# A change to a kernel

A Trainium2 kernel in raw Bass. Each change is traced through the code before it is run; then its result is given, and at the end why.

## The inputs

From the reference program:

~~~python
kernel_name = 'mk_sandwich_d1_jaxref_r4_9cf318'
~~~

The reference program's inputs, by name, type and shape:

~~~text
L0_attn_x: float32 [4, 1024, 256]
L0_attn_ln_w: float32 [256]
L0_attn_ln_b: float32 [256]
L0_attn_uv_w: float32 [1152, 256]
L0_attn_uv_b: float32 [1152]
L0_attn_gamma: float32 [2, 128]
L0_attn_beta: float32 [2, 128]
L0_attn_w: float32 [255]
L0_attn_o_w: float32 [256, 512]
L0_attn_o_b: float32 [256]
L0_ffn_ln_g: float32 [256]
L0_ffn_ln_b: float32 [256]
L0_ffn_attn_w: float32 [256, 256]
L0_ffn_attn_b: float32 [256]
L0_ffn_gate_w: float32 [256, 8]
L0_ffn_w1: float32 [8, 256, 1024]
L0_ffn_b1: float32 [8, 1024]
L0_ffn_w2: float32 [8, 1024, 256]
L0_ffn_b2: float32 [8, 256]
L0_ffn_next_w: float32 [256, 256]
L0_ffn_next_b: float32 [256]
~~~

## The kernel

This version passes the check below. Parts that the changes do not touch are left out, as marked.

~~~python
import concourse.bass as bass
from concourse import mybir
from contextlib import ExitStack
import numpy as np
f32 = mybir.dt.float32
f32r = mybir.dt.float32r
ACT = mybir.ActivationFunctionType
ALU = mybir.AluOpType
P = 128
B, T, H = 4, 1024, 256
KH = H // P
E = 512
# ... lines 13 to 15 left out
HALF = 512
NH = T // HALF
TT = T // P
TH = HALF // P
NX = 8
DFF = 1024
KF = DFF // P
EPS = 1e-5
BW = 2 * T - P
# ... lines 25 to 28 left out
C_UVB, C_LNW, C_LNB, C_GQ, C_GK, C_BQ, C_BK, C_GQS, C_GKS, C_BQS, C_BKS, C_FG, C_FB, C_AB, C_END = (
# ... lines 30 to 32 left out
def product(nc, out, w_hi, w_lo, x_hi, x_lo, start, stop):
    nc.tensor.matmul(out, w_lo, x_hi, start=start, stop=False)
    nc.tensor.matmul(out, w_hi, x_lo, start=False, stop=False)
    return nc.tensor.matmul(out, w_hi, x_hi, start=False, stop=stop)
# ... lines 37 to 40 left out
    for sem, value in waits:
        eng.wait_ge(sem, value)
def program(nc, x, uvw, ow, w, cols, vbias, obias, cos, sin, w1, w2, aw, nw, b1, b2, nbias, out):
# ... lines 44 to 47 left out
    with ctx:
        def sb(name, shape, dt=f32):
            return ctx.enter_context(nc.sbuf_tensor(name, shape, dt))
        def sem(name):
            return ctx.enter_context(nc.semaphore(name))
        ow_hi, ow_lo = sb("ow_hi", [P, KE, H], f32r), sb("ow_lo", [P, KE, H], f32r)
        bias = sb("bias", [P, BW])
# ... lines 55 to 57 left out
        ident = sb("ident", [P, P])
        mhalf, eps, zero = sb("mhalf", [P, TT, 1]), sb("eps", [P, TT, 1]), sb("zero", [P, TT, 1])
# ... lines 60 to 67 left out
        b1c, b2c = sb("b1c", [P, NX * KF]), sb("b2c", [P, NX * KH])
        xraw6, xmv = sb("xraw6", [P, TH, 6]), sb("xmv", [P, TH, 2])
        graw6, gmv = sb("graw6", [P, TH, 6]), sb("gmv", [P, TH, 2])
# ... lines 71 to 73 left out
        g1, g2 = sb("g1", [P, TH, 1]), sb("g2", [P, TH, 1])
# ... lines 75 to 77 left out
        xin = sb("xin", [P, TT, H])
        xhat = sb("xhat", [P, TH, H])
        stage = sb("stage", [P, 2, HALF])
        base, swap = sb("base", [P, HALF]), sb("swap", [P, HALF])
        tq, tqs, tk, tks = (sb(n, [P, HALF]) for n in ("tq", "tqs", "tk", "tks"))
# ... lines 83 to 90 left out
        kn_hi, kn_lo = sb("kn_hi", [P, KR, HALF], f32r), sb("kn_lo", [P, KR, HALF], f32r)
        kt = sb("kt", [P, 2, HALF])
        u = sb("u", [P, KE, T])
        end = nc.sbuf_base
        def region(start, stop, *tensors):
            placed, start = [], -(-start // 32) * 32
            for name, shape, dt in tensors:
                placed.append(nc.alloc_sbuf_tensor_at(name, shape, dt, offset=start))
                start += 4 * int(np.prod(shape[1:]))
            assert start <= stop, (tensors[0], start, stop)
            return placed
# ... lines 102 to 104 left out
        (aw_raw, aw_hi, aw_lo, w1_raw, w1_hi, w1_lo,
# ... lines 106 to 108 left out
         xr,
         nb_row, ratio_row) = region(
            projecting, scoring,
            ("aw_raw", [P, KH, H], f32), ("aw_hi", [P, KH, H], f32r), ("aw_lo", [P, KH, H], f32r),
            ("w1_raw", [P, KH, DFF], f32), ("w1_hi", [P, KH, DFF], f32r), ("w1_lo", [P, KH, DFF], f32r),
            ("xf", [P, TH, H], f32), ("l5", [P, TH, H], f32),
            ("xa", [P, KH, HALF], f32), ("l5T", [P, KH, HALF], f32),
            ("l5_hi", [P, KH, HALF], f32r), ("l5_lo", [P, KH, HALF], f32r),
            ("xa_hi", [P, KH, HALF], f32r), ("xa_lo", [P, KH, HALF], f32r),
            ("xr", [P, TH, H], f32), ("nb_row", [P, 2, H], f32), ("ratio_row", [P, HALF], f32))
        w2_raw, nw_raw, nw_hi, nw_lo = region(
# ... lines 120 to 131 stand in the diff
        def turn_bank(e, k):
            return M[k]
        def attn_bank(e, d):
            return M[d] if is_first(e) else M[KH + d]
        def before(e, f):
# ... lines 137 to 139 left out
        ow_raw = o32[:, :, :].rearrange("p e t -> p (e t)")[:, 0:KE * H].rearrange("p (k n) -> p k n", k=KE)
# ... lines 141 to 230 left out
        acc_read = sem("acc_read")
# ... lines 232 to 245 left out
        nb_loaded = sem("nb_loaded")
# ... lines 247 to 257 left out
        xr_loaded = sem("xr_loaded")
# ... lines 259 to 263 left out
        g2_ready = sem("g2_ready")
        gn_ready = sem("gn_ready")
# ... lines 266 to 282 left out
        y_staged = sem("y_staged")
        y_ready = sem("y_ready")
        next_done = sem("next_done")
        g_biased = sem("g_biased")
        g_ready = sem("g_ready")
# ... lines 288 to 293 stand in the diff
        def _(sp):
            uvw_v = uvw.rearrange("(k p) n -> p k n", p=P)
            sp.dma_start(xin[:, 0:2, :], xh_v[0, 0, :, 0:2, :]).then_inc(x0_loaded, 16)
            sp.dma_start(xin[:, 2:TH, :], xh_v[0, 0, :, 2:TH, :]).then_inc(x2_loaded, 16)
            sp.dma_start(uvw_raw[:, :, 2 * E:], uvw_v[:, :, 2 * E:]).then_inc(uvw_b_loaded, 16)
# ... lines 299 to 306 left out
            sp.dma_start(bias[:, SKEW0:SKEW1],
# ... lines 308 to 311 left out
            sp.dma_start(b2c[:, :], b2).then_inc(b_loaded, 16)
# ... lines 313 to 343 left out
            def load_residual(e):
                sp.wait_ge(out_stored, 32 * e)
                for m in range(2):
                    sp.dma_start(xr[:, 2 * m:2 * m + 2, :], xe_v[m, e]).then_inc(xr_loaded, 16)
            def store(e):
                sp.wait_ge(out_ready, e + 1)
                for m in range(2):
                    sp.dma_start(out_v[m, e], xr[:, 2 * m:2 * m + 2, :]).then_inc(out_stored, 16)
# ... lines 352 to 364 left out
            for r in range(2):
                sp.dma_start(nb_row[:, r, :], nbias.partition_broadcast(P)).then_inc(nb_loaded, 16)
# ... lines 367 to 398 left out
                load_ratio(e + 2)
            load_w1(NX - 1)
            load_w2(NX - 1)
            store(NX - 3)
            load_residual(NX - 2)
# ... lines 404 to 410 stand in the diff
        def _(pool):
            nc.gpsimd.memset(ident[:, :], 0.0).then_inc(ident_steps, 1)
            nc.gpsimd.memset(eps[:, :, :], EPS)
            nc.gpsimd.memset(zero[:, :, :], 0.0)
            nc.gpsimd.memset(mhalf[:, :, :], -0.5).then_inc(mhalf_set, 1)
            pool.wait_ge(ident_steps, 1)
            nc.gpsimd.affine_select(out=ident[:, :], in_=ident[:, :], compare_op=ALU.not_equal, fill=1.0,
                                    base=0, pattern=[[-1, P]], channel_multiplier=1).then_inc(ident_steps, 1)
            pool.wait_ge(mhalf_set, 1)
            def normalise(c, h):
# ... lines 421 to 424 left out
                ts = slice(h * TH, (h + 1) * TH)
                var = mv[:, ts, 1:2]
                nc.gpsimd.tensor_tensor(ve[:, ts, :], var, eps[:, ts, :], ALU.add).then_inc(ln_steps, 1)
                nc.gpsimd.tensor_tensor(nm[:, ts, :], zero[:, ts, :], mv[:, ts, 0:1], ALU.subtract)
                pool.wait_ge(ln_steps, n + 1)
                nc.gpsimd.tensor_tensor(vv[:, ts, :], ve[:, ts, :], eps[:, ts, :], ALU.mult).then_inc(ln_steps, 1)
                pool.wait_ge(ln_steps, n + 2)
                nc.gpsimd.tensor_tensor(vv[:, ts, :], vv[:, ts, :], var, ALU.add).then_inc(ln_steps, 1)
                pool.wait_ge(ln_steps, n + 3)
                nc.gpsimd.tensor_tensor(rr[:, ts, :], vv[:, ts, :], mhalf[:, ts, :], ALU.pow).then_inc(ln_steps, 1)
                pool.wait_ge(ln_steps, n + 4)
                nc.gpsimd.tensor_tensor(nmrr[:, ts, :], nm[:, ts, :], rr[:, ts, :], ALU.mult).then_inc(rr_ready, 1)
            def normalise_once(c, h):
                ts = slice(h * TH, (h + 1) * TH)
                nc.gpsimd.tensor_tensor(r1[:, ts, :], ve[:, ts, :], mhalf[:, ts, :], ALU.pow).then_inc(r1_steps, 1)
                pool.wait_ge(r1_steps, 2 * c + h - 1)
                nc.gpsimd.tensor_tensor(nmr[:, ts, :], nm[:, ts, :], r1[:, ts, :], ALU.mult).then_inc(r1_ready, 1)
            def first_rate(c):
                ts = slice(*chunk_tiles[c])
                pool.wait_ge(first_vv, c + 1)
                nc.gpsimd.tensor_tensor(rr[:, ts, :], vv[:, ts, :], mhalf[:, ts, :], ALU.pow).then_inc(first_rr, 1)
            def first_shortcut_rates():
                pool.wait_ge(first_mv, 3)
                nc.gpsimd.tensor_tensor(ve[:, :, :], mv[:, :, 1:2], eps[:, :, :], ALU.add).then_inc(first_steps, 1)
                nc.gpsimd.tensor_tensor(nm[:, :, :], zero[:, :, :], mv[:, :, 0:1], ALU.subtract)
                pool.wait_ge(first_steps, 1)
                nc.gpsimd.tensor_tensor(r1[:, :, :], ve[:, :, :], mhalf[:, :, :], ALU.pow).then_inc(first_steps, 1)
                pool.wait_ge(first_steps, 2)
                nc.gpsimd.tensor_tensor(nmr[:, :, :], nm[:, :, :], r1[:, :, :], ALU.mult).then_inc(r1_ready, 2)
# ... lines 454 to 476 left out
            def rope_k_affine(c, h):
# ... lines 478 to 480 left out
                nc.gpsimd.tensor_scalar(tk[:, :], base[:, :], col[:, C_GK:C_GK + 1], col[:, C_BK:C_BK + 1],
                                        ALU.mult, ALU.add).then_inc(rope_k_steps, 1)
                nc.gpsimd.tensor_scalar(tks[:, :], swap[:, :], col[:, C_GKS:C_GKS + 1], col[:, C_BKS:C_BKS + 1],
                                        ALU.mult, ALU.add).then_inc(base_read_k, 1)
            def rope_k(c, h):
# ... lines 486 to 488 left out
                nc.gpsimd.tensor_tensor(tk[:, :], tk[:, :], cosT[:, cs], ALU.mult).then_inc(rope_k_steps, 1)
                pool.wait_ge(base_read_k, 2 * c + h + 1)
                nc.gpsimd.tensor_tensor(tks[:, :], tks[:, :], sinT[:, cs], ALU.mult).then_inc(rope_k_steps, 1)
                pool.wait_ge(rope_k_steps, n + 3)
                nc.gpsimd.tensor_tensor(tk[:, :], tk[:, :], tks[:, :], ALU.add).then_inc(k_staged, 1)
# ... lines 494 to 498 left out
            def rates(b, h):
                pool.wait_ge(astats_ready, 2 * b + h + 1)
                n = 2 * (2 * b + h)
                nc.gpsimd.tensor_tensor(ave[:, :, :], amv[:, :, 1:2], eps[:, 0:TH, :], ALU.add).then_inc(fin_steps, 1)
                pool.wait_ge(fin_steps, n + 1)
                nc.gpsimd.tensor_tensor(anm[:, :, :], zero[:, 0:TH, :], amv[:, :, 0:1], ALU.subtract)
                nc.gpsimd.tensor_tensor(ar[:, :, :], ave[:, :, :], mhalf[:, 0:TH, :], ALU.pow).then_inc(fin_steps, 1)
                pool.wait_ge(fin_steps, n + 2)
                nc.gpsimd.tensor_tensor(anmr[:, :, :], anm[:, :, :], ar[:, :, :], ALU.mult).then_inc(ar_ready, 1)
# ... lines 508 to 545 left out
            def factors(e):
# ... lines 547 to 551 left out
                nc.gpsimd.tensor_tensor(e1[:, :, :], var, eps[:, 0:TH, :], ALU.add).then_inc(eln_steps, 1)
# ... lines 553 to 555 left out
                nc.gpsimd.tensor_tensor(e3[:, :, :], e1[:, :, :], eps[:, 0:TH, :], ALU.mult).then_inc(eln_steps, 1)
                pool.wait_ge(eln_steps, n + 3)
                nc.gpsimd.tensor_tensor(e3[:, :, :], e3[:, :, :], var, ALU.add).then_inc(eln_steps, 1)
                pool.wait_ge(eln_steps, n + 4)
                nc.gpsimd.tensor_tensor(e4[:, :, :], e3[:, :, :], mhalf[:, 0:TH, :], ALU.pow).then_inc(eln_steps, 1)
                nc.gpsimd.tensor_tensor(e2[:, :, :], e1[:, :, :], mhalf[:, 0:TH, :], ALU.pow).then_inc(eln_steps, 1)
                pool.wait_ge(eln_steps, n + 6)
                nc.gpsimd.tensor_tensor(e6[:, :, :], e5[:, :, :], e4[:, :, :], ALU.mult).then_inc(e4_ready, 1)
                nc.gpsimd.tensor_tensor(e7[:, :, :], e3[:, :, :], e4[:, :, :], ALU.mult).then_inc(eln_steps, 1)
                pool.wait_ge(eln_steps, n + 7)
                nc.gpsimd.tensor_tensor(ratio[:, :, :], e7[:, :, :], e2[:, :, :], ALU.mult).then_inc(ratio_ready, 1)
            def result_rate(e):
                pool.wait_ge(gstats_ready, e + 1)
                n = e
                nc.gpsimd.tensor_tensor(g1[:, :, :], gmv[:, :, 1:2], eps[:, 0:TH, :], ALU.add).then_inc(gfin_steps, 1)
                pool.wait_ge(gfin_steps, n + 1)
                nc.gpsimd.tensor_tensor(g2[:, :, :], g1[:, :, :], mhalf[:, 0:TH, :], ALU.pow).then_inc(g2_ready, 1)
            def result(e):
                pool.wait_ge(gn_ready, e + 1)
                pool.wait_ge(xr_loaded, 32 * (e + 1))
                nc.gpsimd.tensor_tensor(xr[:, :, :], xr[:, :, :], g[:, :, :], ALU.add).then_inc(out_ready, 1)
            def w2_low(e, q):
                ks = slice(q * WQ2, (q + 1) * WQ2)
                pool.wait_ge(w2_hi_ready, NQ * e + q + 1)
                nc.gpsimd.tensor_tensor(w2_lo[:, ks, :], w2_raw[:, ks, :], w2_hi[:, ks, :].bitcast(f32),
                                        ALU.subtract).then_inc(w2_ready, 1)
            def expert(e, first, last, ahead):
                if first:
# ... lines 584 to 587 left out
                if first:
                    rates(B - 1, 1)
                w2_low(e, 3)
                if not first:
# ... lines 592 to 594 left out
                if first:
# ... lines 596 to 604 left out
            nc.gpsimd.tensor_tensor(uvw_lo[:, 1, E:2 * E], uvw_raw[:, 1, E:2 * E], uvw_hi[:, 1, E:2 * E].bitcast(f32),
                                    ALU.subtract).then_inc(uvw_v_split, 1)
# ... lines 607 to 609 left out
            nc.gpsimd.tensor_tensor(uvw_lo[:, :, 0:E], uvw_raw[:, :, 0:E], uvw_hi[:, :, 0:E].bitcast(f32),
                                    ALU.subtract).then_inc(uvw_u_split, 1)
# ... lines 612 to 619 left out
                stage2(b, True)
                stage1(b + 1)
            stage2(B - 1, False)
            expert(0, True, False, True)
            expert(1, False, False, True)
            with pool.Fori(2, NX - 2) as e:
# ... lines 626 to 636 stand in the diff
            act.dma_start(uvw_raw[:, :, E:2 * E], uvw.rearrange("(k p) n -> p k n", p=P)[:, :, E:2 * E]
                          ).then_inc(uvw_v_loaded, 16)
            act.dma_start(vb_row[:, :], vbias.partition_broadcast(P)).then_inc(vb_loaded, 16)
            act.dma_start(wrow[:, :], w.partition_broadcast(P)).then_inc(w_loaded, 16)
            def xn(c, m):
# ... lines 642 to 649 left out
                nc.scalar.activation(xn_hi[:, k, h * HALF:(h + 1) * HALF], W[2 + m % 2][:, :], ACT.Identity,
                                     bias=shift, scale=gain)
                nc.scalar.activation(stage[:, m % 2, :], W[2 + m % 2][:, :], ACT.Identity,
                                     bias=shift, scale=gain).then_inc(xn_staged, 1)
            def o_high(b, h, e):
                act.wait_ge(acc_read, 8 * b + KE * h + e + 1)
                act.wait_ge(proj_done, 4 * b + 2 * h)
                nc.scalar.activation(o_hi[:, e, :], o32[:, e, :], ACT.Copy).then_inc(o_hi_ready, 1)
            def hat(c, h):
                act.wait_ge(rr_ready, 2 * c + h - 1)
                act.wait_ge(tr_done, 4 * c + 2 * h)
                for t in range(TH):
                    g = h * TH + t
                    last = nc.scalar.activation(xhat[:, t, :], xin[:, g, :], ACT.Identity, bias=nmrr[:, g, :],
                                                scale=rr[:, g, :])
                last.then_inc(xhat_ready, 1)
            def first_xn(c):
                a, b = chunk_tiles[c]
                act.wait_ge(tr_done, c + 1 if c < 2 else 4)
                for k in range(KH):
                    gain, shift = col[:, C_LNW + k:C_LNW + k + 1], col[:, C_LNB + k:C_LNB + k + 1]
                    src = chunk_bank[c][k][:, 0:(b - a) * P]
                    nc.scalar.activation(xn_hi[:, k, a * P:b * P], src, ACT.Identity, bias=shift, scale=gain)
                    nc.scalar.activation(chunk_copy[c][k], src, ACT.Identity, bias=shift, scale=gain
# ... lines 674 to 678 left out
            def first_u_tile(i):
                h, e = i // KE, i % KE
                act.wait_ge(uv_done, first_done(f"u{i}"))
                nc.scalar.activation(u[:, e, h * HALF:(h + 1) * HALF], first_bank[f"u{i}"][:, :], ACT.Silu,
                                     bias=col[:, C_UVB + e:C_UVB + e + 1]).then_inc(u_ready, 1)
# ... lines 684 to 693 left out
            def anorm(b, h):
                act.wait_ge(ar_ready, 2 * b + h + 1)
                for t in range(TH):
                    g = h * TH + t
                    last = nc.scalar.activation(x1o[:, g, :], x1o[:, g, :], ACT.Identity, bias=anmr[:, t, :],
                                                scale=ar[:, t, :])
                last.then_inc(an_ready, 1)
            def kn_high(b, n):
# ... lines 702 to 704 left out
                nc.scalar.activation(kn_hi[:, n % KR, :], kt[:, n % 2, :], ACT.Copy).then_inc(kn_hi_ready, 1)
# ... lines 706 to 719 left out
            def u_tile(c, i):
                h, e = i // KE, i % KE
                act.wait_ge(uv_done, 18 * c + 2 + 2 * i + 2)
                act.wait_ge(acc_read, 8 * c)
                bank = W[(3 + 2 * i) % 4] if i < TT - 1 else A[3]
                nc.scalar.activation(u[:, e, h * HALF:(h + 1) * HALF], bank[:, :], ACT.Silu,
                                     bias=col[:, C_UVB + e:C_UVB + e + 1]).then_inc(u_ready, 1)
            def high(c, h, staged, src, dst, ready):
                act.wait_ge(staged, 2 * c + h + 1)
                act.wait_ge(qk_done, 16 * c)
                nc.scalar.activation(dst[:, h * HALF:(h + 1) * HALF], src[:, :], ACT.Copy).then_inc(ready, 1)
# ... lines 731 to 780 left out
            def shortcut(b, t):
# ... lines 782 to 784 left out
                nc.scalar.activation(x1o[:, t, :], xin[:, t, :], ACT.Identity, bias=nmr[:, t, :],
                                     scale=r1[:, t, :]).then_inc(x1_ready, 1)
            def stage2(b, ahead):
                for n in range(16):
# ... lines 789 to 795 left out
                    if n == 3 and is_first(b):
                        act.wait_ge(ow_loaded, 16)
                        nc.scalar.activation(ow_hi[:, :, :], ow_raw, ACT.Copy).then_inc(ow_hi_ready, 1)
# ... lines 799 to 805 left out
                    if not ahead:
                        if n == 4:
                            nc.scalar.activation(warm[:, :], zero[:, 0, :], ACT.Gelu)
                            act.wait_ge(aw_loaded, 16)
                            nc.scalar.activation(aw_hi[:, :, :], aw_raw[:, :, :], ACT.Copy).then_inc(small_hi, 1)
# ... lines 811 to 829 left out
            def inner(e):
# ... lines 831 to 834 left out
                for t in range(TH):
                    last = nc.scalar.activation(l5[:, t, :], xf[:, t, :], ACT.Identity, bias=e6[:, t, :],
                                                scale=e4[:, t, :])
                last.then_inc(l5_ready, 1)
            def turned(e, k):
# ... lines 840 to 847 left out
                nc.scalar.activation(l5_hi[:, k, :], turn_bank(e, k)[:, :], ACT.Identity, bias=shift, scale=gain)
                nc.scalar.activation(l5T[:, k, :], turn_bank(e, k)[:, :], ACT.Identity, bias=shift, scale=gain
                                     ).then_inc(l5_staged, 1)
            def xa_high(e, d):
                act.wait_ge(xa_staged, 2 * e + d + 1)
                act.wait_ge(up_done, KF * e)
                nc.scalar.activation(xa_hi[:, d, :], xa[:, d, :], ACT.Copy).then_inc(xa_hi_ready, 1)
            def hidden(e, f):
# ... lines 856 to 860 left out
                nc.scalar.activation(h_hi[:, f % HR, :], HB[f % 2][:, :], ACT.Gelu, bias=b)
                nc.scalar.activation(h32[:, f % 2, :], HB[f % 2][:, :], ACT.Gelu, bias=b).then_inc(h_staged, 1)
            def y_high(e, d):
                act.wait_ge(next_done, 2 * e)
                act.wait_ge(y_ready, 2 * e)
# ... lines 866 to 869 left out
                nc.scalar.activation(y_hi[:, d, :], Y[d][:, :], ACT.Identity, bias=b2c[:, bass.ds(e * KH + d, 1)]
                                     ).then_inc(y_staged, 1)
            def gelu_out(e):
                for r in range(2):
                    act.wait_ge(g_biased, 2 * e + r + 1)
                    nc.scalar.activation(g[:, 2 * r:2 * r + 2, :], g[:, 2 * r:2 * r + 2, :], ACT.Gelu
                                         ).then_inc(g_ready, 1)
            def w1_high(e, q):
                act.wait_ge(w1_loaded, 16 * (e + 1))
                ns = slice(q * WQ1, (q + 1) * WQ1)
                nc.scalar.activation(w1_hi[:, :, ns], w1_raw[:, :, ns], ACT.Copy).then_inc(w1_hi_ready, 1)
            def w2_high(e, q):
                act.wait_ge(w2_loaded, 16 * (e + 1))
                ks = slice(q * WQ2, (q + 1) * WQ2)
                nc.scalar.activation(w2_hi[:, ks, :], w2_raw[:, ks, :], ACT.Copy).then_inc(w2_hi_ready, 1)
            def expert(e, first, last, ahead):
                for f in range(KF):
                    hidden(e, f)
                    if f == 0 and first:
                        o_high(B - 1, 1, KE - 1)
                    if f == 0 and not first:
                        w2_high(e, 1)
                    if f == 1 and first:
                        act.wait_ge(kv_done, 16 * B)
                        w2_high(e, 0)
                        w2_high(e, 1)
                    if f == 1:
# ... lines 897 to 911 stand in the diff
                        turned(e + 1, 0)
                        turned(e + 1, 1)
                    if f == 6 and not last:
                        w1_high(e + 1, 0)
                if not last:
                    w2_high(e + 1, 0)
# ... lines 918 to 926 left out
            nc.scalar.activation(uvw_hi[:, :, E:2 * E], uvw_raw[:, :, E:2 * E], ACT.Copy).then_inc(uvw_v_hi, 1)
# ... lines 928 to 930 left out
            nc.scalar.activation(uvw_hi[:, :, 2 * E:], uvw_raw[:, :, 2 * E:], ACT.Copy).then_inc(uvw_b_hi, 1)
            first_xn(1)
            act.wait_ge(uvw_u_loaded, 16)
            nc.scalar.activation(uvw_hi[:, :, 0:E], uvw_raw[:, :, 0:E], ACT.Copy).then_inc(uvw_u_hi, 1)
# ... lines 935 to 946 left out
            act.wait_ge(b_loaded, 32)
            expert(0, True, False, True)
            expert(1, False, False, True)
            with act.Fori(2, NX - 2) as e:
                expert(e, False, False, True)
# ... lines 952 to 962 stand in the diff
                tiles = range(h * TH, (h + 1) * TH)
                for t in tiles:
                    last = nc.vector.bn_stats(raw6[:, t, :], xin[:, t, :])
                last.then_inc(stats_raw, 1)
                wait_apart(dve, (x0_loaded, 16), (stats_raw, 2 * c + h - 1))
# ... lines 968 to 970 left out
            def first_stats(c):
# ... lines 972 to 980 left out
                nc.vector.tensor_scalar(vv[:, a:b, :], mv[:, a:b, 1:2], 1.0 + EPS, EPS * EPS, ALU.mult, ALU.add
                                        ).then_inc(first_vv, 1)
            def first_hats(c):
# ... lines 984 to 987 left out
                for t in range(a, b):
                    last = nc.vector.tensor_scalar(xhat[:, t % TH, :], xin[:, t, :], mv[:, t, 0:1], rr[:, t, :],
                                                   ALU.subtract, ALU.mult)
                last.then_inc(first_hat, 1)
            def first_xn_low(c):
                a, b = chunk_tiles[c]
                for k in range(KH):
                    dve.wait_ge(first_staged, KH * c + k + 1)
                    nc.vector.tensor_tensor(xn_lo[:, k, a * P:b * P], chunk_copy[c][k],
                                            xn_hi[:, k, a * P:b * P].bitcast(f32), ALU.subtract
                                            ).then_inc(first_ready, 1)
            def first_v_bias(i):
# ... lines 1000 to 1002 left out
                nc.vector.tensor_tensor(spare[i % 4], first_bank[f"v{i}"][:, :], vb_row[:, :], ALU.add
                                        ).then_inc(v_biased, 1)
            def first_v_low(i):
                dve.wait_ge(v_staged, i + 1)
                nc.vector.tensor_tensor(v_lo[:, i, :], spare[i % 4], v_hi[:, i, :].bitcast(f32),
                                        ALU.subtract).then_inc(v_ready, 1)
            def xn_low(c, m):
# ... lines 1010 to 1012 left out
                nc.vector.tensor_tensor(xn_lo[:, k, cs], stage[:, m % 2, :], xn_hi[:, k, cs].bitcast(f32),
                                        ALU.subtract).then_inc(xn_ready, 1)
            def gate_low(b, h):
                for e in range(KE):
                    dve.wait_ge(o_hi_ready, 8 * b + KE * h + e + 1)
                    nc.vector.tensor_tensor(o_lo[:, e, :], o32[:, e, :], o_hi[:, e, :].bitcast(f32),
                                            ALU.subtract).then_inc(o_ready, 1)
            def gate(b, h):
                for e in range(KE):
# ... lines 1022 to 1026 left out
                    nc.vector.tensor_tensor(o32[:, e, :], A[e][:, :], u[:, e, h * HALF:(h + 1) * HALF],
                                            ALU.mult).then_inc(acc_read, 1)
            def residual(b, h, r):
# ... lines 1030 to 1034 left out
                nc.vector.tensor_tensor(pair, W[2 + r][:, :], pair, ALU.add).then_inc(a_ready, 1)
# ... lines 1036 to 1052 left out
            def rope_q(c, h):
# ... lines 1054 to 1057 left out
                nc.vector.tensor_scalar(tq[:, :], base[:, :], col[:, C_GQ:C_GQ + 1], col[:, C_BQ:C_BQ + 1],
                                        ALU.mult, ALU.add).then_inc(rope_q_steps, 1)
                nc.vector.tensor_scalar(tqs[:, :], swap[:, :], col[:, C_GQS:C_GQS + 1], col[:, C_BQS:C_BQS + 1],
                                        ALU.mult, ALU.add).then_inc(base_read_q, 1)
                dve.wait_ge(rope_q_steps, n + 1)
                nc.vector.tensor_tensor(tq[:, :], tq[:, :], cosT[:, cs], ALU.mult).then_inc(rope_q_steps, 1)
            def rope_q_sum(c, h):
                dve.wait_ge(rope_q_steps, 2 * (2 * c + h) + 2)
                dve.wait_ge(q_sin_ready, 2 * c + h + 1)
                nc.vector.tensor_tensor(tq[:, :], tq[:, :], tqs[:, :], ALU.add).then_inc(q_staged, 1)
# ... lines 1068 to 1079 left out
            def v_low(c, i):
                dve.wait_ge(v_staged, TT * c + i + 1)
                nc.vector.tensor_tensor(v_lo[:, i, :], stage[:, i % 2, :], v_hi[:, i, :].bitcast(f32),
                                        ALU.subtract).then_inc(v_ready, 1)
            def kn_low(b, n):
                dve.wait_ge(kn_hi_ready, 16 * b + n + 1)
                nc.vector.tensor_tensor(kn_lo[:, n % KR, :], kt[:, n % 2, :], kn_hi[:, n % KR, :].bitcast(f32),
                                        ALU.subtract).then_inc(kn_ready, 1)
            def scaled(b, n):
# ... lines 1089 to 1092 left out
                nc.vector.scalar_tensor_tensor(kt[:, n % 2, :], W[n % 2][:, :], S ** -0.5,
                                               bias[:, c0:c0 + HALF], ALU.mult, ALU.add).then_inc(t_ready, 1)
            def squared(b, n):
                dve.wait_ge(t_ready, 16 * b + n + 1)
                nc.vector.scalar_tensor_tensor(kt[:, n % 2, :], kt[:, n % 2, :], 0.0, kt[:, n % 2, :],
                                               ALU.max, ALU.mult).then_inc(kn_staged, 1)
            def first_stage1():
# ... lines 1100 to 1102 left out
                nc.vector.tensor_tensor(uvw_lo[:, :, 2 * E:], uvw_raw[:, :, 2 * E:],
                                        uvw_hi[:, :, 2 * E:].bitcast(f32), ALU.subtract).then_inc(uvw_b_split, 1)
# ... lines 1105 to 1158 left out
            def stage2(b, ahead):
                for n in range(16):
# ... lines 1161 to 1175 left out
                    if n == 4 and is_first(b):
                        dve.wait_ge(ow_hi_ready, 1)
                        nc.vector.tensor_tensor(ow_lo[:, :, :], ow_raw, ow_hi[:, :, :].bitcast(f32),
                                                ALU.subtract).then_inc(ow_split, 1)
# ... lines 1180 to 1185 left out
                    if not ahead:
                        if n == 10:
                            dve.wait_ge(small_hi, 1)
                            nc.vector.tensor_tensor(aw_lo[:, :, :], aw_raw[:, :, :], aw_hi[:, :, :].bitcast(f32),
                                                    ALU.subtract).then_inc(small_split, 1)
# ... lines 1191 to 1231 left out
            def gnorm(e):
                dve.wait_ge(g2_ready, e + 1)
# ... lines 1234 to 1236 left out
                last.then_inc(gn_ready, 1)
            def l5_low(e, k):
                dve.wait_ge(l5_staged, 2 * e + k + 1)
                nc.vector.tensor_tensor(l5_lo[:, k, :], l5T[:, k, :], l5_hi[:, k, :].bitcast(f32),
                                        ALU.subtract).then_inc(l5T_ready, 1)
# ... lines 1242 to 1246 left out
            def xa_sum(e, d):
                dve.wait_ge(x4T_ready, 2 * e + d + 1)
                dve.wait_ge(attn_done, 2 * e + d + 1)
                nc.vector.scalar_tensor_tensor(xa[:, d, :], attn_bank(e, d)[:, :], col[:, C_AB + d:C_AB + d + 1],
                                               xa[:, d, :], ALU.add, ALU.add).then_inc(xa_staged, 1)
            def xa_low(e):
                for d in range(KH):
                    dve.wait_ge(xa_hi_ready, 2 * e + d + 1)
                    nc.vector.tensor_tensor(xa_lo[:, d, :], xa[:, d, :], xa_hi[:, d, :].bitcast(f32),
                                            ALU.subtract).then_inc(xa_ready, 1)
            def h_low(e, f):
                dve.wait_ge(h_staged, KF * e + f + 1)
                nc.vector.tensor_tensor(h_lo[:, f % HR, :], h32[:, f % 2, :], h_hi[:, f % HR, :].bitcast(f32),
                                        ALU.subtract).then_inc(h_ready, 1)
            def y_low(e, d):
                dve.wait_ge(y_staged, 2 * e + d + 1)
                nc.vector.scalar_tensor_tensor(y_lo[:, d, :], Y[d][:, :], b2c[:, bass.ds(e * KH + d, 1)],
                                               y_hi[:, d, :].bitcast(f32), ALU.add, ALU.subtract
                                               ).then_inc(y_ready, 1)
            def next_bias(e, r):
                dve.wait_ge(next_done, 2 * e + r + 1)
                nc.vector.tensor_tensor(g[:, 2 * r:2 * r + 2, :].rearrange("p t d -> p (t d)"), M[2 + r][:, :],
                                        nb_row[:, :, :].rearrange("p t d -> p (t d)"), ALU.add
                                        ).then_inc(g_biased, 1)
            def gstats(e):
                dve.wait_ge(g_ready, 2 * e + 2)
# ... lines 1273 to 1276 left out
                for t in range(TH):
                    last = nc.vector.bn_aggr(gmv[:, t, :], graw6[:, t, :])
                last.then_inc(gstats_ready, 1)
            def w1_low(e, q):
                ns = slice(q * WQ1, (q + 1) * WQ1)
                dve.wait_ge(w1_hi_ready, NQ * e + q + 1)
                nc.vector.tensor_tensor(w1_lo[:, :, ns], w1_raw[:, :, ns], w1_hi[:, :, ns].bitcast(f32),
                                        ALU.subtract).then_inc(w1_ready, 1)
            def expert(e, first, last, ahead):
                for f in range(KF):
# ... lines 1287 to 1289 left out
                    if f == 0 and first:
                        astats(B - 1, 0)
                    if f == 1 and first:
                        last_anorm(0)
                    if f == 1 and not first:
                        w1_low(e, 2)
                    if f == 2 and first:
# ... lines 1297 to 1299 left out
                    if f == 2 and not first:
                        w1_low(e, 3)
                        dve.wait_ge(out_ready, e - 1)
                        next_bias(e - 1, 0)
                        next_bias(e - 1, 1)
                    if f == 4 and first:
                        last_anorm(1)
# ... lines 1307 to 1312 stand in the diff
                        l5_low(e + 1, 0)
                        l5_low(e + 1, 1)
                        x4_turned(e + 1, 0)
# ... lines 1316 to 1322 stand in the diff
                if not last:
                    xa_sum(e + 1, 1)
                    xa_low(e + 1)
                y_low(e, 0)
                if not last:
# ... lines 1328 to 1335 left out
            nc.vector.tensor_tensor(uvw_lo[:, 0, E:2 * E], uvw_raw[:, 0, E:2 * E], uvw_hi[:, 0, E:2 * E].bitcast(f32),
                                    ALU.subtract).then_inc(uvw_v_split, 1)
# ... lines 1338 to 1352 left out
            gate_low(B - 1, 1)
            expert(0, True, False, True)
            dve.wait_ge(nb_loaded, 32)
            expert(1, False, False, True)
            with dve.Fori(2, NX - 2) as e:
# ... lines 1358 to 1397 stand in the diff
                h, k = m // KH, m % KH
                if k == 0:
                    pe.wait_ge(xhat_ready, 2 * c + h - 1)
                if m >= 2:
                    pe.wait_ge(xn_staged, 4 * c + m - 5)
                for t in range(TH):
                    last = nc.tensor.transpose(W[2 + m % 2][:, t * P:(t + 1) * P], xhat[:, t, k * P:(k + 1) * P],
                                               ident[:, :])
                last.then_inc(tr_done, 1)
            def projection(b, h, r):
                j = 2 * h + r
                for s in range(2):
                    t = 2 * r + s
                    for e in range(KE):
                        last = product(nc, W[2 + r][:, s * H:(s + 1) * H], o_hi[:, e, t * P:(t + 1) * P],
# ... lines 1413 to 1415 left out
            def uv(c, bank, w_slices, x_slices, swapped=False):
# ... lines 1417 to 1422 left out
                for k in range(KH):
                    last = product(nc, bank[:, :], wh[k], wl[k], xh[k], xl[k], k == 0, k == KH - 1)
                last.then_inc(uv_done, 1)
            def warm_up(count):
                for _ in range(count):
                    nc.tensor.matmul(A[1][:, 0:P], ident[:, :], ident[:, :], start=True, stop=True)
            def first_transposes(c):
                a, b = chunk_tiles[c]
                pe.wait_ge(first_hat, c + 1)
                for k in range(KH):
                    for t in range(a, b):
                        last = nc.tensor.transpose(chunk_bank[c][k][:, (t - a) * P:(t - a + 1) * P],
                                                   xhat[:, t % TH, k * P:(k + 1) * P], ident[:, :])
                    if c == 2 or k == KH - 1:
                        last.then_inc(tr_done, 1)
            def first_uv(name):
                bank, i = first_bank[name], int(name[1])
                if name[0] == "v":
                    uv(0, bank, slice(E, 2 * E), slice(i * P, (i + 1) * P), swapped=True)
                elif name[0] == "u":
                    e, h = i % KE, i // KE
                    uv(0, bank, slice(e * P, (e + 1) * P), slice(h * HALF, (h + 1) * HALF))
# ... lines 1445 to 1538 left out
            def attend(b, n):
# ... lines 1540 to 1543 left out
                for e in range(KE):
                    if j == 0 and h:
                        pe.wait_ge(acc_read, 8 * b + e + 1)
                    if n == 0 and e == 0:
                        pe.wait_ge(acc_read, 8 * b)
# ... lines 1549 to 1594 left out
            def attn(e):
# ... lines 1596 to 1598 left out
                for d in range(KH):
                    ds = slice(d * P, (d + 1) * P)
                    for k in range(KH):
                        last = product(nc, attn_bank(e, d)[:, :], aw_hi[:, k, ds], aw_lo[:, k, ds], l5_hi[:, k, :],
                                       l5_lo[:, k, :], k == 0, k == KH - 1)
                    last.then_inc(attn_done, 1)
            def up(e, f):
# ... lines 1606 to 1610 left out
                if is_first(e) and f < 2:
                    pe.wait_ge(acc_read, 8 * B - KE + f + 1)
                fs = slice(f * P, (f + 1) * P)
                for k in range(KH):
                    last = product(nc, HB[f % 2][:, :], w1_hi[:, k, fs], w1_lo[:, k, fs], xa_hi[:, k, :],
                                   xa_lo[:, k, :], k == 0, k == KH - 1)
                last.then_inc(up_done, 1)
            def down(e, f):
                if f == 0:
                    pe.wait_ge(y_ready, 2 * e)
# ... lines 1621 to 1623 left out
                for d in range(KH):
                    ds = slice(d * P, (d + 1) * P)
                    last = product(nc, Y[d][:, :], w2_hi[:, f, ds], w2_lo[:, f, ds], h_hi[:, f % HR, :],
                                   h_lo[:, f % HR, :], f == 0, False)
                last.then_inc(down_done, 1)
            def down_last(e, d):
                ds = slice(d * P, (d + 1) * P)
                for f in (KF - 2, KF - 1):
# ... lines 1632 to 1634 left out
                    last = product(nc, Y[d][:, :], w2_hi[:, f, ds], w2_lo[:, f, ds], h_hi[:, f % HR, :],
                                   h_lo[:, f % HR, :], False, f == KF - 1)
                    if d == KH - 1:
                        last.then_inc(down_done, 1)
                if d == 0:
                    last.then_inc(y_done, 1)
            def next_tile(out, t):
                ts = slice(t * P, (t + 1) * P)
                for k in range(KH):
# ... lines 1644 to 1649 stand in the diff
                    for s in range(2):
                        last = next_tile(M[2 + r][:, s * H:(s + 1) * H], 2 * r + s)
                    last.then_inc(next_done, 1)
            def expert(e, first, last, ahead):
                if first:
                    up(e, 0)
                for f in range(KF):
                    if f == 2 and not first:
# ... lines 1658 to 1660 left out
                    if f == KF - 1 and not last:
                        if not first:
                            pe.wait_ge(g_biased, 2 * e)
                        attn(e + 1)
                    if f == 2 and first:
# ... lines 1666 to 1668 left out
                        projection(B - 1, 1, 1)
                    if f >= 2:
                        down(e, f - 2)
                    if f == 3 and not last:
                        if first:
# ... lines 1674 to 1679 stand in the diff
                    up(e + 1, 0)
            pe.wait_ge(ident_steps, 2)
            warm_up(16)
            first_transposes(0)
            warm_up(4)
# ... lines 1685 to 1692 left out
            stage2(B - 1, False)
            expert(0, True, False, True)
            pe.wait_ge(small_split, 2)
            expert(1, False, False, True)
            with pe.Fori(2, NX - 2) as e:
# ... lines 1698 to 1706 stand in the diff
    from concourse.bass_utils import run_bass_kernel_spmd
    a = {k: np.asarray(v) for k, v in inputs.items()}
    def columns(v):
        return v.reshape(-1, P).T
    gamma, beta = a["L0_attn_gamma"], a["L0_attn_beta"]
# ... lines 1712 to 1721 left out
    arrays = {
        "x": a["L0_attn_x"].reshape(B * T, H),
# ... lines 1724 to 1744 left out
    args.append(nc.dram_tensor("out", [B * T, H], f32, kind="ExternalOutput").ap())
    program(nc, *args)
    result = run_bass_kernel_spmd(nc, [fed], core_ids=[0])
    return result.results[0]["out"].reshape(B, T, H)
~~~

## The check

Each version is built for the chip and then run in the instruction-level simulator with its race detector on. The run must end, and the outputs must be finite and agree with the reference within bounds. A version can fail by a data race, a semaphore race, a deadlock, NaN or inf, wrong values, a read of memory that it has not written, or a refusal by the build. The simulator fills memory that was never written with NaN and refuses most reads of bytes that still belong to an earlier tile.

## Change 1, to the kernel above

~~~diff
--- before.py
+++ after.py
@@ -120,12 +120,13 @@
             scoring, attending,
             ("w2_raw", [P, KF, H], f32), ("nw_raw", [P, KH, H], f32),
             ("nw_hi", [P, KH, H], f32r), ("nw_lo", [P, KH, H], f32r))
-        w2_hi, w2_lo, h_hi, h_lo, h32, y_hi, y_lo, g = region(
+        w2_hi, w2_lo, h_hi, h_lo, h32, y_hi, y_lo, g, gnm, minus, nb_hi, nb_pair = region(
             attending, end,
             ("w2_hi", [P, KF, H], f32r), ("w2_lo", [P, KF, H], f32r),
             ("h_hi", [P, HR, HALF], f32r), ("h_lo", [P, HR, HALF], f32r), ("h32", [P, 2, HALF], f32),
             ("y_hi", [P, KH, HALF], f32r), ("y_lo", [P, KH, HALF], f32r),
-            ("g", [P, TH, H], f32))
+            ("g", [P, TH, H], f32),
+            ("gnm", [P, TH, 1], f32), ("minus", [2, P], f32r), ("nb_hi", [2, H], f32r), ("nb_pair", [2, H], f32r))
         W = [ctx.enter_context(nc.psum_tensor(f"W{i}", [P, HALF], f32)) for i in range(4)]
         A = [ctx.enter_context(nc.psum_tensor(f"A{i}", [P, HALF], f32)) for i in range(KE)]
         HB, Y, M = A[0:2], A[2:4], [W[2], W[3], W[0], W[1]]
@@ -288,6 +289,15 @@
         gstats_raw = sem("gstats_raw")
         gstats_ready = sem("gstats_ready")
         gfin_steps = sem("gfin_steps")
+        minus_set = sem("minus_set")
+        nb_hi_ready = sem("nb_hi_ready")
+        nb_split = sem("nb_split")
+        last_rate = sem("last_rate")
+        last_shift = sem("last_shift")
+        last_normed = sem("last_normed")
+        last_normed_dve = sem("last_normed_dve")
+        last_pool = sem("last_pool")
+        last_dve = sem("last_dve")
         out_ready = sem("out_ready")
         block = ctx.enter_context(nc.Block())
         @block.sync
@@ -404,7 +414,10 @@
             store(NX - 2)
             load_residual(NX - 1)
             for t in range(TH):
-                sp.wait_ge(out_ready, NX + t)
+                if t < TH // 2:
+                    sp.wait_ge(last_pool, t + 1)
+                else:
+                    sp.wait_ge(last_dve, t + 1 - TH // 2)
                 sp.dma_start(out_v[t // 2, NX - 1, :, t % 2, :], xr[:, t, :]).then_inc(out_stored, 16)
             sp.wait_ge(out_stored, 32 * (NX - 1) + 16 * TH)
         @block.gpsimd
@@ -626,11 +639,10 @@
                 expert(e, False, False, True)
             expert(NX - 2, False, False, False)
             expert(NX - 1, False, True, False)
-            for t in range(TH):
-                pool.wait_ge(gstats_ready, NX + t)
-                nc.gpsimd.tensor_tensor(g1[:, t, :], gmv[:, t, 1:2], eps[:, t, :], ALU.add).then_inc(gfin_steps, 1)
-                pool.wait_ge(gfin_steps, NX + t)
-                nc.gpsimd.tensor_tensor(g2[:, t, :], g1[:, t, :], mhalf[:, t, :], ALU.pow).then_inc(g2_ready, 1)
+            pool.wait_ge(xr_loaded, 32 * NX)
+            for t in range(TH // 2):
+                pool.wait_ge(last_normed, t + 1)
+                nc.gpsimd.tensor_tensor(xr[:, t, :], xr[:, t, :], g[:, t, :], ALU.add).then_inc(last_pool, 1)
         @block.scalar
         def _(act):
             act.dma_start(col[:, :], cols).then_inc(col_loaded, 16)
@@ -897,15 +909,20 @@
                         if not first:
                             w1_high(e, 2)
                         w2_high(e, 2)
-                    if f == 2:
                         if not first:
                             w1_high(e, 3)
-                        w2_high(e, 3)
+                    if f == 2:
                         if not last:
                             inner(e + 1)
+                        w2_high(e, 3)
                     if f == 3 and first:
                         act.wait_ge(nw_loaded, 16)
                         nc.scalar.activation(nw_hi[:, :, :], nw_raw[:, :, :], ACT.Copy).then_inc(small_hi, 1)
+                        act.wait_ge(nb_loaded, 32)
+                        act.wait_ge(acc_read, 8 * B)
+                        nc.scalar.activation(minus[:, :], ident[0:2, :], ACT.Copy, bias=-1.0, scale=0.0
+                                             ).then_inc(minus_set, 1)
+                        nc.scalar.activation(nb_hi[:, :], nb_row[0:2, 0, :], ACT.Copy).then_inc(nb_hi_ready, 1)
                     if f == 3 and not first:
                         gelu_out(e - 1)
                     if f == 3 and not last:
@@ -952,11 +969,22 @@
             expert(NX - 2, False, False, False)
             expert(NX - 1, False, True, False)
             act.wait_ge(down_done, KF * NX)
-            nc.scalar.activation(y_hi[:, 1, :], Y[1][:, :], ACT.Identity, bias=b2c[:, NX * KH - 1:NX * KH]
-                                 ).then_inc(y_staged, 1)
+            for r in range(2):
+                rs = slice(r * HALF // 2, (r + 1) * HALF // 2)
+                nc.scalar.activation(y_hi[:, 1, rs], Y[1][:, rs], ACT.Identity, bias=b2c[:, NX * KH - 1:NX * KH]
+                                     ).then_inc(y_staged, 1)
+            def last_gelu(t):
+                act.wait_ge(next_done, 2 * (NX - 1) + t + 1)
+                nc.scalar.activation(g[:, t, :], M[t][:, 0:H], ACT.Gelu).then_inc(g_ready, 1)
+            def last_norm(t):
+                act.wait_ge(last_shift, t + 1)
+                nc.scalar.activation(g[:, t, :], g[:, t, :], ACT.Identity, bias=gnm[:, t, :], scale=g2[:, t, :]
+                                     ).then_inc(last_normed, 1)
+            act.wait_ge(out_ready, NX - 1)
             for t in range(TH):
-                act.wait_ge(g_biased, 2 * (NX - 1) + t + 1)
-                nc.scalar.activation(g[:, t, :], g[:, t, :], ACT.Gelu).then_inc(g_ready, 1)
+                last_gelu(t)
+            for t in range(TH - 1):
+                last_norm(t)
         @block.vector
         def _(dve):
             def stats(c, h):
@@ -1307,6 +1335,11 @@
                         dve.wait_ge(small_hi, 2)
                         nc.vector.tensor_tensor(nw_lo[:, :, :], nw_raw[:, :, :], nw_hi[:, :, :].bitcast(f32),
                                                 ALU.subtract).then_inc(small_split, 1)
+                        dve.wait_ge(nb_hi_ready, 1)
+                        dve.wait_ge(acc_read, 8 * B)
+                        nc.vector.scalar_tensor_tensor(nb_pair[:, :], nb_hi[:, :].bitcast(f32), ident[0:2, 1:2],
+                                                       nb_row[0:2, 0, :], ALU.mult, ALU.subtract
+                                                       ).then_inc(nb_split, 1)
                     if f == 3 and not first:
                         gstats(e - 1)
                     if f == 3 and not last:
@@ -1316,7 +1349,7 @@
                         x4_turned(e + 1, 1)
                     if f == 5 and ahead:
                         xstats(e + 2)
-                    if f == 6 and not first:
+                    if f == (5 if last else 6) and not first:
                         gnorm(e - 1)
                     if f == 6 and not last:
                         w1_low(e + 1, 0)
@@ -1358,40 +1391,51 @@
                 expert(e, False, False, True)
             expert(NX - 2, False, False, False)
             expert(NX - 1, False, True, False)
-            dve.wait_ge(y_staged, 2 * NX)
             for r in range(2):
                 rs = slice(r * HALF // 2, (r + 1) * HALF // 2)
+                dve.wait_ge(y_staged, 2 * NX + r)
                 nc.vector.scalar_tensor_tensor(y_lo[:, 1, rs], Y[1][:, rs], b2c[:, NX * KH - 1:NX * KH],
                                                y_hi[:, 1, rs].bitcast(f32), ALU.add, ALU.subtract
                                                ).then_inc(y_ready, 1)
-            dve.wait_ge(out_ready, NX - 1)
-            def last_bias(t):
-                dve.wait_ge(next_done, 2 * (NX - 1) + t + 1)
-                nc.vector.tensor_tensor(g[:, t, :], M[t][:, 0:H], nb_row[:, 0, :], ALU.add).then_inc(g_biased, 1)
             def last_stats(t):
                 dve.wait_ge(g_ready, 2 * (NX - 1) + t + 1)
                 nc.vector.bn_stats(graw6[:, t, :], g[:, t, :]).then_inc(gstats_raw, 1)
+            def last_aggregate(t):
                 dve.wait_ge(gstats_raw, NX + t)
                 nc.vector.bn_aggr(gmv[:, t, :], graw6[:, t, :]).then_inc(gstats_ready, 1)
-            def last_result(t):
-                dve.wait_ge(g2_ready, NX + t)
-                nc.vector.tensor_scalar(g[:, t, :], g[:, t, :], gmv[:, t, 0:1], g2[:, t, :],
-                                        ALU.subtract, ALU.mult).then_inc(gn_ready, 1)
-                dve.wait_ge(gn_ready, NX + t)
-                dve.wait_ge(xr_loaded, 32 * NX)
-                nc.vector.tensor_tensor(xr[:, t, :], xr[:, t, :], g[:, t, :], ALU.add).then_inc(out_ready, 1)
-            last_bias(0)
-            last_bias(1)
+            def last_scale(t):
+                dve.wait_ge(gstats_ready, NX + t)
+                nc.vector.tensor_scalar(g2[:, t, :], gmv[:, t, 1:2], EPS, -0.5, ALU.add, ALU.pow
+                                        ).then_inc(last_rate, 1)
+            def last_offset(t):
+                dve.wait_ge(last_rate, t + 1)
+                nc.vector.tensor_scalar(gnm[:, t, :], gmv[:, t, 0:1], g2[:, t, :], -1.0, ALU.mult, ALU.mult
+                                        ).then_inc(last_shift, 1)
+            def last_add(t):
+                nc.vector.tensor_tensor(xr[:, t, :], xr[:, t, :], g[:, t, :], ALU.add).then_inc(last_dve, 1)
             last_stats(0)
-            last_bias(2)
+            last_aggregate(0)
             last_stats(1)
-            last_bias(3)
-            last_result(0)
+            last_scale(0)
+            last_aggregate(1)
+            last_offset(0)
+            last_scale(1)
             last_stats(2)
+            last_offset(1)
+            last_aggregate(2)
             last_stats(3)
-            last_result(1)
-            last_result(2)
-            last_result(3)
+            last_scale(2)
+            last_aggregate(3)
+            last_offset(2)
+            last_scale(3)
+            dve.wait_ge(xr_loaded, 32 * NX)
+            dve.wait_ge(last_normed, TH - 1)
+            last_add(2)
+            dve.wait_ge(last_rate, TH)
+            nc.vector.tensor_scalar(g[:, TH - 1, :], g[:, TH - 1, :], gmv[:, TH - 1, 0:1], g2[:, TH - 1, :],
+                                    ALU.subtract, ALU.mult).then_inc(last_normed_dve, 1)
+            dve.wait_ge(last_normed_dve, 1)
+            last_add(3)
         @block.tensor
         def _(pe):
             def transposes(c, m):
@@ -1644,6 +1688,12 @@
                     last = product(nc, out, y_hi[:, k, ts], y_lo[:, k, ts], nw_hi[:, k, :], nw_lo[:, k, :],
                                    k == 0, k == KH - 1)
                 return last
+            def last_bias(t):
+                nc.tensor.matmul(M[t][:, 0:H], minus[:, :], nb_pair[:, :], start=True, stop=False)
+            def last_next(t, k):
+                ts = slice(t * P, (t + 1) * P)
+                return product(nc, M[t][:, 0:H], y_hi[:, k, ts], y_lo[:, k, ts], nw_hi[:, k, :], nw_lo[:, k, :],
+                               False, k == KH - 1)
             def next_layer(e):
                 pe.wait_ge(y_ready, 2 * (e + 1))
                 for r in range(2):
@@ -1674,6 +1724,12 @@
                             pe.wait_ge(a_ready, 4 * B)
                         turn(e + 1, 0)
                         turn(e + 1, 1)
+                if last:
+                    pe.wait_ge(g_biased, 2 * (NX - 1))
+                    pe.wait_ge(minus_set, 1)
+                    pe.wait_ge(nb_split, 1)
+                    for t in range(TH):
+                        last_bias(t)
                 down_last(e, 0)
                 down_last(e, 1)
                 if not last:
@@ -1698,9 +1754,12 @@
                 expert(e, False, False, True)
             expert(NX - 2, False, False, False)
             expert(NX - 1, False, True, False)
+            pe.wait_ge(y_ready, 2 * NX - 1)
+            for t in range(TH):
+                last_next(t, 0)
             for t in range(TH):
                 pe.wait_ge(y_ready, 2 * NX + t // 2)
-                next_tile(M[t][:, 0:H], t).then_inc(next_done, 1)
+                last_next(t, 1).then_inc(next_done, 1)
 def kernel(**inputs):
     import numpy as np
     import concourse.bacc as bacc
~~~

### Trace

1. The hunks in order.
- Region `attending..end`: adds `gnm` 16 B, `minus` 512 B, `nb_hi` 1024 B and `nb_pair` 1024 B per partition after `g`.
- Nine semaphores are added.
- SP: the last four stores wait on `last_pool` 1, 2 and `last_dve` 1, 2.
- Pool: the `g1`/`g2` tail is replaced by adds for tiles 0 and 1.
- ACT expert: `w1_high(e, 3)` moves to f=1, and `inner(e + 1)` moves ahead of `w2_high(e, 3)`. Expert 0 makes `minus` and `nb_hi`.
- ACT tail: `y_hi[:, 1]` in halves, Gelu direct from `M[t]`, norm of tiles 0 to 2.
- DVE: `nb_pair`, the last `gnorm` at f=5, a new tail order, and a `y_staged` wait per half.
- PE: bias matmuls into `M[t]` before `down_last`, then k=0 and k=1 products.

2. Is the bias algebra right? `ident[0:2, 1:2]` is (0, 1). Row 0 of `nb_pair` is 0·hi − nb = −nb, rounded to f32r. Row 1 is hi − nb. `minus` is 0·ident − 1 = −1. The K=2 product gives hi + (nb − hi) = nb. The operands have two partitions from partition 0, and `M[t][:, 0:H]` is 256 fp32 columns in one bank. This closes.

3. Who writes these bytes first? ACT waits `nb_loaded` 32 and `acc_read` 8·B = 32. `gate` adds 4 per half over 8 halves, giving 32. DVE waits `nb_hi_ready` 1, so it is behind the `nb_row` load too. PE waits `minus_set` 1 and `nb_split` 1. The `ident` reads follow `tr_done`, whose transposes follow `ident_steps` 2. The `acc_read` wait covers an alias with `u`. The size of `HR` and the value of `attending` are left out, so the 2576 B sum against `end` cannot be formed.

4. Are the M banks free at `last_bias`? M[2] and M[3] were last read by `next_bias(NX-2)`, and `g_biased` 14 covers both reads. M[0] and M[1] were read by `turned(7, k)`. That is followed by `l5_low`, attn, `xa_sum` and `xa_low`, and `up(7, 0)` needs those results. The start=True matmul is the only group in each bank, and `last_next` uses start False throughout. Accumulation is sound.

5. PE tail counts. `y_ready` is 2·7 + 1 = 15 after `y_low(7, 0)`, matching `2 * NX - 1`. The halves raise it to 16 and 17, matching `2 * NX + t // 2` for t=0,1 and t=2,3. `next_done` rises from 14 to 18, and `last_gelu` waits 15 to 18. ACT reads M[t] after PE has finished that bank, while PE writes another bank. This closes.

6. Is g reused safely? ACT waits `out_ready` NX−1 = 7, given by `result(6)` after reading `g`. `result(6)` needs `gn_ready` 7 from `gnorm(6)`, now at f=5. `gnorm(6)` needs `g2_ready` from Pool, and Pool needs `gstats(6)` at f=3, earlier on DVE. No cycle in the printed lines.

7. DVE tail semaphores. `gstats_raw`: the old waits `NX + t` fit the passing count. `last_stats(0)` makes 8, `last_aggregate(0)` waits 8, and tile 3 makes 11. `gstats_ready` runs 8 to 11 and `last_scale(t)` waits those values. `last_rate` is 1 to 4. `last_shift` is 1 to 3, and ACT norms only tiles 0 to 2. `last_normed` reaches 3, and DVE waits 3. Tile 3 waits `last_rate` 4, writes `g`, then waits `last_normed_dve` 1 before the add. Stores sum to 16·4 as before. `xr_loaded` 32·8 precedes every add. Each same-engine read after write has its wait. `bn_stats` finishes reading `g` before the in-place norm through the aggregate, scale and offset chain.

8. The reordered ACT expert. `w1_high(e, 3)` at f=1 follows `hidden(e, 1)`, so up of e−1 has finished with `w1_hi`. `inner(e + 1)` now stands before `w2_high(e, 3)`, and Pool's `w2_low(e, 3)` waits for that. Does Pool issue `factors(e + 1)` only after `w2_low(e, 3)`? DVE's `xstats(e + 2)` runs in expert e under `ahead`, which suggests that factors for e+1 were made an expert earlier. For expert 0 the lines are left out, so a cycle there is neither shown nor excluded.

9. The `y_hi` halves. Before: ACT read all of `Y[1]`, raised `y_staged` to 16, and DVE waited `2 * NX` before its first read of that bank. Now ACT's r=0 reads `Y[1][:, 0:256]` and raises `y_staged` to 16, then r=1 reads `Y[1][:, 256:512]` with no wait. DVE's r=0 waits `y_staged` 16 and reads `Y[1][:, 0:256]`. Does anything hold ACT r=1 apart from DVE r=0? ACT waits on nothing between the halves, and DVE r=0 does not wait for 17. The two reads are unordered.

10. Do they share a bank? `Y` is `A[2:4]`, so `Y[1]` is `A[3]`, [128, 512] fp32 = 2 KiB, exactly one bank. Both reads cover all four quadrants of it. The Trainium skill's PSUM page says any two different engines on one bank and quadrant at once raise `PSUM_COLLISION`, ScalarE read against VectorE read included and at disjoint columns too, and that the reads mostly return wrong data. The column split gives no protection.

11. Is the overlap real in time? ACT r=1 is queued directly behind r=0 and reads 256 columns. DVE is already waiting for 16 and starts when r=0 completes. The windows coincide on the ordinary schedule. Elsewhere the printed code keeps the two engines apart: `y_low(e, d)` waits for the full `y_high(e, d)` on its bank.

12. Weighing. The values, counts and new operands all close. The first fault met is the unordered ACT and DVE access to bank `A[3]` in the tail, a PSUM bank conflict. The remaining doubt is whether the detector counts two reads of disjoint columns. The left-out factor placement for expert 0 is a smaller risk of a hang. The forecast is a data race of the bank-conflict kind.

Verdict before the run: it fails with a data race (chance of passing: 42 in 100).

### Result

The version was refused by the build.

~~~text
AssertionError: SBUF tensor minus_79 offset=212976 not aligned to 32
  line 1805, in kernel: program(nc, *args)
  line 123, in program: w2_hi, w2_lo, h_hi, h_lo, h32, y_hi, y_lo, g, gnm, minus, nb_hi, nb_pair = region(
  line 98, in region: placed.append(nc.alloc_sbuf_tensor_at(name, shape, dt, offset=start))
~~~

## Trying a fix

The message names `minus`, placed at offset 212976, which is not a multiple of 32. `region` rounds only its first start up to 32; after that it adds 4 · prod(shape[1:]) per tensor, with no rounding. `gnm` is [P, TH, 1] with TH = 4, so it takes 16 bytes from 212960 = 32 · 6655, and the next start is 16 bytes off. The change set this off by putting that small tensor before `minus`. `nb_hi` and `nb_pair` would be off as well. A repair has to give all four aligned starts. Placing `gnm` last does so without padding: 212960, 213472, 214496 and 215520 are multiples of 32. The unpacking order must follow. The other printed region entries have sizes that are multiples of 32.

~~~diff
--- before.py
+++ after.py
@@ -121,5 +121,5 @@
             ("w2_raw", [P, KF, H], f32), ("nw_raw", [P, KH, H], f32),
             ("nw_hi", [P, KH, H], f32r), ("nw_lo", [P, KH, H], f32r))
-        w2_hi, w2_lo, h_hi, h_lo, h32, y_hi, y_lo, g, gnm, minus, nb_hi, nb_pair = region(
+        w2_hi, w2_lo, h_hi, h_lo, h32, y_hi, y_lo, g, minus, nb_hi, nb_pair, gnm = region(
             attending, end,
             ("w2_hi", [P, KF, H], f32r), ("w2_lo", [P, KF, H], f32r),
@@ -127,5 +127,5 @@
             ("y_hi", [P, KH, HALF], f32r), ("y_lo", [P, KH, HALF], f32r),
             ("g", [P, TH, H], f32),
-            ("gnm", [P, TH, 1], f32), ("minus", [2, P], f32r), ("nb_hi", [2, H], f32r), ("nb_pair", [2, H], f32r))
+            ("minus", [2, P], f32r), ("nb_hi", [2, H], f32r), ("nb_pair", [2, H], f32r), ("gnm", [P, TH, 1], f32))
         W = [ctx.enter_context(nc.psum_tensor(f"W{i}", [P, HALF], f32)) for i in range(4)]
         A = [ctx.enter_context(nc.psum_tensor(f"A{i}", [P, HALF], f32)) for i in range(KE)]
~~~

All four starts become aligned and the unpacked names match, so this refusal should go. The total stays 2576 bytes, ending at 215536; whether that stays within `end` rests on left-out lines, though likely it does. The refusal came before anything ran, so the unordered reads of `Y[1]` by ACT r=1 and DVE r=0 are still untested and may show as a race. That is the main risk, ahead of the space total. Chance of passing: 62 in 100.

The patched version was refused by the build.

~~~text
DOES NOT COMPILE: (TensorScalarPtr: I-3765)Source Kernel "kernel:"File "kernel.py",line 1408 [INTERNAL_ERROR] [NCC_IXCG864] ISA check failed
 6# 0x00005598CB2A459B in bin/walrus_driver
[cut]
~~~

### A second try, on top of the first

The first fault is gone: the build now passes the placement and reaches code generation, where one that it hid shows. The message, which is cut, refuses a `TensorScalarPtr` at line 1408. Counted from the hunk's 1391, that is the `tensor_scalar` in `last_scale`, which the change added: `ALU.add`, then `ALU.pow` on VectorE. A DVE `tensor_scalar` with two immediates and mult/add stands in `first_stats` and was built, and every other printed `ALU.pow` is a Pool `tensor_tensor` against `mhalf`, so `pow` here is the likely offender. A repair must give `g2` and `last_rate` from Pool, as before the change; `gfin_steps` stands at 7, so `NX + t` fits. Steps 9 to 11's bank overlap on `Y[1]` is mended too: DVE waits for both halves.

~~~diff
--- before.py
+++ after.py
@@ -640,4 +640,9 @@
             expert(NX - 2, False, False, False)
             expert(NX - 1, False, True, False)
+            for t in range(TH):
+                pool.wait_ge(gstats_ready, NX + t)
+                nc.gpsimd.tensor_tensor(g1[:, t, :], gmv[:, t, 1:2], eps[:, t, :], ALU.add).then_inc(gfin_steps, 1)
+                pool.wait_ge(gfin_steps, NX + t)
+                nc.gpsimd.tensor_tensor(g2[:, t, :], g1[:, t, :], mhalf[:, t, :], ALU.pow).then_inc(last_rate, 1)
             pool.wait_ge(xr_loaded, 32 * NX)
             for t in range(TH // 2):
@@ -1394,5 +1399,5 @@
             for r in range(2):
                 rs = slice(r * HALF // 2, (r + 1) * HALF // 2)
-                dve.wait_ge(y_staged, 2 * NX + r)
+                dve.wait_ge(y_staged, 2 * NX + 1)
                 nc.vector.scalar_tensor_tensor(y_lo[:, 1, rs], Y[1][:, rs], b2c[:, NX * KH - 1:NX * KH],
                                                y_hi[:, 1, rs].bitcast(f32), ALU.add, ALU.subtract
@@ -1404,8 +1409,4 @@
                 dve.wait_ge(gstats_raw, NX + t)
                 nc.vector.bn_aggr(gmv[:, t, :], graw6[:, t, :]).then_inc(gstats_ready, 1)
-            def last_scale(t):
-                dve.wait_ge(gstats_ready, NX + t)
-                nc.vector.tensor_scalar(g2[:, t, :], gmv[:, t, 1:2], EPS, -0.5, ALU.add, ALU.pow
-                                        ).then_inc(last_rate, 1)
             def last_offset(t):
                 dve.wait_ge(last_rate, t + 1)
@@ -1417,16 +1418,12 @@
             last_aggregate(0)
             last_stats(1)
-            last_scale(0)
             last_aggregate(1)
             last_offset(0)
-            last_scale(1)
             last_stats(2)
             last_offset(1)
             last_aggregate(2)
             last_stats(3)
-            last_scale(2)
             last_aggregate(3)
             last_offset(2)
-            last_scale(3)
             dve.wait_ge(xr_loaded, 32 * NX)
             dve.wait_ge(last_normed, TH - 1)
~~~

No printed VectorE instruction then uses `pow`. Pool's `last_rate` runs 1 to 4, each after `gstats_ready` 8 to 11, so `last_offset` and the tile 3 norm have both statistics and rate. No cycle appears: Pool makes all rates before its adds, and no DVE aggregate waits on an add. `gn_ready` 7 keeps the old `g2` readers ahead. The remaining risk is a second refusal, such as the two-partition `minus` or `nb_pair` operations, or a hang in left-out lines. Chance of passing: 76 in 100.

The patched version passed the check.

The run confirms that both refusals are gone and that the patched version ends with right values; it was not run on a chip. The two patches together cure both faults. That a repair "must" take the rate from Pool, as the second try says, is too strict: the run shows that Pool will do, not that nothing else would. It gives up `last_scale` on VectorE and the overlap of DVE's first half with ACT's second. No run tested the `y_staged` wait alone, so neither its need nor `pow` as the exact offender is proven. The two ACT halves now serve no earlier DVE start and could be one activation, with DVE's wait back at `2 * NX`.

## Why change 1 failed

Two rules decide this case. The first, an offset that is a multiple of 32, comes from the allocator's assertion, and the rounding in `region` points to it. Before the change every printed region entry had a size that kept this alignment, so the bare additions did no harm.

The second showed only after the first was mended: code generation subjects each instruction to an ISA check, and the fused add and `pow` in a VectorE `tensor_scalar` did not pass it. The message of the second refusal points to that instruction as a whole. The last run passed once it was gone, which fits `pow` as the part refused but does not isolate it. What protected the earlier tail was that Pool formed the rate in two `tensor_tensor` instructions, an add with `eps` and a power with `mhalf`. The `tensor_scalar` left in `last_offset` multiplies twice, with one pointer scalar and one immediate, and it was built.

On a chip. The build refuses this version, so no program exists and nothing reaches a chip.

The trace in hindsight. Step 3 stopped short. It took the added tensors only as a sum of 2576 B and left the check there because the size of `HR` and the value of `attending` are left out. It never put the sizes in order, although step 1 had listed `gnm` directly before `minus` and `region` was printed. The absolute offset was not needed.

Step 7 checked the semaphore counts of `last_scale` but not whether VectorE accepts its operations. The removed Pool lines, and every other printed `ALU.pow`, were the hint to ask.

Steps 9 to 11 named a third fault: ACT and DVE reading halves of `Y[1]`, one bank, with no order between them. The printed lines and the PSUM page support it, but no version with that overlap reached a run, and the patched version orders the reads, so it is unconfirmed. Step 12 ranked it first although a build refusal precedes every run. Its statement that the new operands all close was false, because `minus` could not be placed.

To carry over. When a change adds tensors to a hand-placed SBUF region, compute each tensor's offset in list order against the alignment the allocator requires, not only the total size. A tensor whose size is not a multiple of that alignment, such as the 16-byte `[P, TH, 1]` here, shifts the tensors placed after it off alignment. When a change moves arithmetic to another engine, check too that the instruction there accepts the operation: right counts and values do not show that it can be built.
